# A change to a kernel

A Trainium2 kernel in Tile for eight cores. Each change is traced through the code before it is run; then its result is given, and at the end why.

## The inputs

From the reference program:

~~~python
kernel_name = 'mk_adaln_d1_jaxref_r8_56bee1'
~~~

The reference program's inputs, by name, type and shape, before any split over the cores:

~~~text
L0_attn_x: bfloat16 [1, 2048, 256]
L0_attn_q_w: bfloat16 [256, 256]
L0_attn_k_w: bfloat16 [256, 256]
L0_attn_v_w: bfloat16 [256, 256]
L0_attn_g_w: bfloat16 [256, 256]
L0_attn_out_w: bfloat16 [256, 256]
L0_attn_fc1_w: bfloat16 [256, 1024]
L0_attn_fc1_b: bfloat16 [1024]
L0_attn_fc2_w: bfloat16 [1024, 256]
L0_attn_fc2_b: bfloat16 [256]
L0_attn_retn_norm_w: bfloat16 [256]
L0_attn_final_norm_w: bfloat16 [256]
L0_ffn_gate_w: bfloat16 [16, 256]
L0_ffn_expert_gate_up: bfloat16 [16, 352, 256]
L0_ffn_expert_down: bfloat16 [16, 256, 176]
L0_ffn_shared_gate_up: bfloat16 [1408, 256]
L0_ffn_shared_down: bfloat16 [256, 704]
L0_ffn_shared_gate_vec: bfloat16 [1, 256]
L0_c: bfloat16 [1, 256]
L0_wmod: bfloat16 [256, 1536]
~~~

## The kernel

This version passes the check below.

~~~python
import contextlib
import numpy as np
import ml_dtypes
import concourse.bass as bass
import concourse.tile as tile
from concourse import mybir
AF = mybir.ActivationFunctionType
ALU = mybir.AluOpType
AX = mybir.AxisListType
BF = mybir.dt.bfloat16
F32 = mybir.dt.float32
ALL8 = ("core_a", "core_b", "hbm")
GROUPS = [list(range(8))]
H, DH, T, EPS = 16, 16, 256, 1e-5
def input_shard_spec():
    return {
        "L0_attn_x": (None, ALL8, None),
        "L0_ffn_expert_gate_up": (ALL8, None, None),
        "L0_ffn_expert_down": (ALL8, None, None),
        "L0_ffn_shared_down": (None, ALL8),
    }
def _constants():
    bf = ml_dtypes.bfloat16
    gam = 1.0 - 2.0 ** (-5.0 - np.arange(H, dtype=np.float64))
    angle = 1.0 / 10000.0 ** np.linspace(0.0, 1.0, DH // 2)
    angle = np.concatenate([angle, angle])
    pos = np.arange(2048, dtype=np.float64)
    cos = np.cos(pos[:, None] * angle)
    sin = np.sin(pos[:, None] * angle)
    sgn = np.where(np.arange(DH) < DH // 2, -1.0, 1.0)
    loc = pos % T
    vdec = 0.25 * gam[None, :] ** (-loc[:, None])
    s = (1.0 - gam[None, :] ** (pos[:, None] + 1)) / (1.0 - gam[None, :])
    invf2 = s * gam[None, :] ** (-2.0 * loc[:, None]) / 16.0
    def shard(t):
        return np.ascontiguousarray(t.reshape(8, 2, 128, 32).transpose(0, 2, 1, 3).reshape(8, 128, 64))
    tab = shard(np.concatenate([vdec, invf2], axis=1)).astype(np.float32)
    cs = shard(np.concatenate([cos, sin * sgn], axis=1)).astype(bf).view(np.float32)
    ws = np.zeros((8, 128, 256))
    for r in range(8):
        for rp in range(r):
            for h in range(H):
                for d in range(DH):
                    ws[r, rp * 16 + d, (h // 8) * 128 + (h % 8) * 16 + d] = gam[h] ** (T * (r - rp))
    mine = np.concatenate([tab, cs, np.ascontiguousarray(ws.astype(bf)).view(np.float32)], axis=2)
    ident = np.eye(128)
    causal = (np.arange(128)[None, :] >= np.arange(128)[:, None]).astype(np.float64)
    bd = np.zeros((128, 136))
    for h in range(8):
        bd[h * 16:(h + 1) * 16, h * 17:(h + 1) * 17] = 1.0
    common = np.ascontiguousarray(np.concatenate([ident, causal, bd], axis=1).astype(bf)).view(np.float32)
    qm = np.zeros((128, 2), np.float32)
    par = (np.arange(128) // 16) % 2
    qm[:, 0] = par == 0
    qm[:, 1] = par == 1
    common = np.concatenate([common, qm], axis=1)
    return (np.ascontiguousarray(mine), np.ascontiguousarray(common))
def kernel(tc, ins, outs):
    with tc.manual_schedule():
        _body(tc, ins, outs)
def _body(tc, ins, outs):
    nc = tc.nc
    out = outs[0]
    mine_np, common_np = _constants()
    mine_d = nc.inline_tensor(mine_np, name="c_mine")
    common_d = nc.inline_tensor(common_np, name="c_common")
    def I(n):
        return ins[n]
    def row(n):
        return I(n).rearrange("(a n) -> a n", a=1)
    with tc.sbuf_pool(name="w", bufs=1) as P, tc.sbuf_pool(name="t2", bufs=2) as P2, \
            tc.sbuf_pool(name="t8", bufs=16) as P8, tc.tile_pool(name="dr", bufs=1, space=bass.MemoryType.DRAM) as PD, \
            tc.psum_pool(name="ptp", bufs=2) as PT, tc.psum_pool(name="pmm", bufs=4) as PM, \
            tc.psum_pool(name="pacc", bufs=2) as PA, contextlib.ExitStack() as stack:
        def psT(shape, name, dt=BF):
            return PT.tile(shape, dt, name=name, tag="tp")
        def psM(shape, name):
            return PM.tile(shape, F32, name=name, tag="mm")
        def psA(shape, name):
            return PA.tile(shape, F32, name=name, tag="acc")
        def load(eng, dst, src):
            return eng.dma_start(out=dst, in_=src)
        TT, TS, STT = nc.vector.tensor_tensor, nc.vector.tensor_scalar, nc.vector.scalar_tensor_tensor
        ACT = nc.scalar.activation
        MM = nc.tensor.matmul
        PLT = nc.gpsimd.tensor_tensor
        I32 = mybir.dt.int32
        R2 = range(2)
        def after(b, a):
            tc.add_manual_dep(b.ins, a.ins.name, mybir.DependencyInfo(mybir.DependencyClass.NoSync, mybir.DependencyReason.DATA),
                              reason="order")
        wz = P.tile([128, 512], BF, name="wz")
        nc.vector.memset(wz[:], 0.0)
        ones = P.tile([128, 128], BF, name="ones")
        nc.vector.memset(ones[:], 1.0)
        rows = P.tile([1, 768], BF, name="rows")
        x = P.tile([128, 2, 256], BF, name="x")
        load(nc.sync, x[:], I("L0_attn_x")[0].rearrange("(i p) e -> p i e", p=128))
        load(nc.scalar, rows[:, 0:256], I("L0_c")[:, :])
        load(nc.gpsimd, rows[:, 256:512], row("L0_attn_retn_norm_w"))
        load(nc.gpsimd, rows[:, 512:768], row("L0_attn_final_norm_w"))
        nc.scalar.preload_act_table(AF.Silu)
        wmod = P.tile([128, 2, 1536], BF, name="wmod")
        wm = I("L0_wmod").rearrange("(k p) n -> p k n", p=128)
        load(nc.sync, wmod[:, :, 0:512], wm[:, :, 0:512])
        common = P.tile([128, 198], F32, name="common")
        load(nc.sync, common[:], common_d[:, :])
        cb16 = common[:, 0:196].bitcast(BF)
        ident, causal, bdm = cb16[:, 0:128], cb16[:, 128:256], cb16[:, 256:392]
        qm = common[:, 196:198]
        w4 = P.tile([128, 2, 1024], BF, name="w4")
        for n, nm in enumerate(["q", "k", "v", "g"]):
            load(nc.sync, w4[:, :, n * 256:(n + 1) * 256], I("L0_attn_%s_w" % nm).rearrange("(k p) n -> p k n", p=128))
        pid = nc.sync.partition_id()
        cm = P.tile([128, 224], F32, name="cm")
        load(nc.sync, cm[:], mine_d[bass.ds(pid, 1)].rearrange("a p c -> (a p) c"))
        tab = cm[:, 0:64].rearrange("p (i c) -> p i c", i=2)
        cs = cm[:, 64:96].bitcast(BF).rearrange("p (i c) -> p i c", i=2)
        ws = cm[:, 96:224].bitcast(BF)
        egu = I("L0_ffn_expert_gate_up").rearrange("e (g f) h -> (e g) f h", g=2)
        guA = P.tile([128, 4, 256], BF, name="guA")
        load(nc.sync, guA[:], egu[:, 0:128, :].rearrange("q f h -> f q h"))
        guB = P.tile([96, 2, 256], BF, name="guB")
        for e in R2:
            load(nc.sync, guB[48 * e:48 * e + 48], egu[2 * e:2 * e + 2, 128:176, :].rearrange("g f h -> f g h"))
        shg = P.tile([88, 2, 256], BF, name="shg")
        load(nc.sync, shg[:], I("L0_ffn_shared_gate_up").rearrange("(g f) h -> f g h", g=2)[bass.ds(pid * 88, 88)])
        load(nc.sync, wmod[:, :, 512:1536], wm[:, :, 512:1536])
        wout = P.tile([128, 2, 256], BF, name="wout")
        load(nc.sync, wout[:], I("L0_attn_out_w").rearrange("(k p) n -> p k n", p=128))
        fc1 = P.tile([128, 2, 1024], BF, name="fc1")
        load(nc.sync, fc1[:], I("L0_attn_fc1_w").rearrange("(k p) n -> p k n", p=128))
        fc2 = P.tile([128, 8, 256], BF, name="fc2")
        dn = P.tile([128, 4, 176], BF, name="dn")
        shd = P.tile([128, 2, 88], BF, name="shd")
        b1r = P.tile([128, 1024], BF, name="b1r")
        nc.gpsimd.memset(b1r[:], 0.0)
        b2r = P.tile([1, 256], BF, name="b2r")
        gw = P.tile([17, 256], BF, name="gw")
        def late_loads():
            load(nc.gpsimd, b1r[0:1], row("L0_attn_fc1_b"))
            load(nc.gpsimd, dn[:], I("L0_ffn_expert_down").rearrange("e (b p) i -> p (e b) i", p=128))
            load(nc.gpsimd, shd[:], I("L0_ffn_shared_down").rearrange("(b p) i -> p b i", p=128))
            load(nc.gpsimd, b2r[:], row("L0_attn_fc2_b"))
            load(nc.gpsimd, gw[0:16], I("L0_ffn_gate_w")[:, :])
            load(nc.gpsimd, gw[16:17], I("L0_ffn_shared_gate_vec")[:, :])
        mhalf = P.tile([128, 2], F32, name="mhalf")
        nc.vector.memset(mhalf[:], -0.5)
        tiny = P.tile([128, 1], F32, name="tiny")
        nc.vector.memset(tiny[:], 1e-30)
        h0 = P.tile([128, 2, 257], F32, name="h0")
        nc.vector.memset(h0[:, :, 256:257], float(16.0 * np.sqrt(EPS)))
        x1s = P.tile([128, 2, 257], F32, name="x1s")
        nc.vector.memset(x1s[:, :, 256:257], float(16.0 * np.sqrt(EPS)))
        r8 = P.tile([128, 2, 8], F32, name="r8")
        nc.vector.memset(r8[:], -3.0e38)
        mine2 = P.tile([96, 2, 256], BF, name="mine2")
        nc.vector.memset(mine2[64:96, 1, :], 0.0)
        mine = P.tile([128, 4, 448], BF, name="mine")
        nc.vector.memset(mine[:, :, 440:448], 0.0)
        dummy = psM([128, 512], "dummy")
        for j in range(5):
            MM(dummy[:], lhsT=wz[:, 0:128], rhs=wz[:], start=True, stop=True)
        sall = P.tile([128, 272], BF, name="sall")
        wall = P.tile([128, 8, 4, 448], BF, name="wall")
        dall = P.tile([128, 8, 512], BF, name="dall")
        rall = P.tile([128, 6, 512], BF, name="rall")
        every = [P.tile([128, 8, 256], BF, name="every")]
        ev1 = [P.tile([128, 8, 128], BF, name="ev%d" % i) for i in R2]
        cc = stack.enter_context(tc.collective(
            replica_groups=GROUPS, shared_outs=[sall[:], wall[:], dall[:], rall[:], every[0][:], ev1[0][:], ev1[1][:]], sems=8))
        def transpose2(p, src):
            for k in R2:
                nc.tensor.transpose(p[:, k, :], src[:, k * 128:(k + 1) * 128], ident)
        PC = nc.vector.tensor_copy
        mv = P.tile([128, 2, 2], F32, name="mv1")
        sts = [P2.tile([128, 6], F32, name="l1st") for i in R2]
        for i in R2:
            nc.vector.bn_stats(sts[i][:], x[:, i, :])
        for i in R2:
            nc.vector.bn_aggr(mv[:, i, :], sts[i][:])
        ve = P.tile([128, 2], F32, name="ve1")
        TS(ve[:], mv[:, :, 1], EPS, None, op0=ALU.add)
        rs1 = P.tile([128, 2], F32, name="rs1")
        PLT(rs1[:], ve[:], mhalf[:], op=ALU.pow)
        late_loads()
        pcb = psM([128, 2, 128], "pcb")
        for k in R2:
            MM(pcb[:, k, :], lhsT=rows[:, k * 128:(k + 1) * 128], rhs=ones[0:1], start=(k == 0), stop=(k == 1), skip_group_check=True)
        scb = P.tile([128, 2, 128], BF, name="scb")
        ACT(scb[:], pcb[:], AF.Silu)
        dummy = psM([128, 512], "dummy")
        for j in range(3):
            MM(dummy[:], lhsT=wz[:, 0:128], rhs=wz[:], start=True, stop=True)
        xh = P.tile([128, 2, 256], BF, name="xh")
        for i in R2:
            TS(xh[:, i, :], x[:, i, :], mv[:, i, 0:1], rs1[:, i:i + 1], op0=ALU.subtract, op1=ALU.mult)
        pc = psM([128, 8], "modc")
        for n in range(4):
            for k in R2:
                MM(pc[:, n:n + 1], lhsT=wmod[:, k, n * 128:(n + 1) * 128], rhs=scb[:, k, 0:1],
                   start=(n == 0 and k == 0), stop=False, skip_group_check=True)
        for n in range(4):
            MM(pc[:, 4 + n:5 + n], lhsT=rows[:, 256 + n * 128:384 + n * 128], rhs=ones[0:1, 0:1], start=False, stop=(n == 3),
               skip_group_check=True)
        xts = []
        for i in R2:
            p = psT([128, 2, 128], "xhT")
            transpose2(p, xh[:, i, :])
            xts.append(p)
        pr = psM([128, 512], "modr")
        for k in R2:
            MM(pr[:], lhsT=scb[:, k, :], rhs=wmod[:, k, 0:512], start=(k == 0), stop=(k == 1))
        mc = P.tile([128, 8], F32, name="mc")
        PC(mc[:], pc[:])
        ab = P.tile([128, 4], F32, name="ab")
        STT(ab[:, 0:2], mc[:, 2:4], 1.0, mc[:, 4:6], op0=ALU.add, op1=ALU.mult)
        TT(ab[:, 2:4], mc[:, 0:2], mc[:, 4:6], op=ALU.mult)
        hT = P.tile([128, 2, 2, 128], BF, name="hT")
        qkb = P.tile([128, 2, 32, 2, 8], BF, name="qkb")
        qk = P.tile([128, 2, 512], BF, name="qk")
        vv = P.tile([128, 2, 16, 17], BF, name="vv")
        sg = P.tile([128, 2, 256], BF, name="sg")
        rst = P.tile([128, 2], F32, name="rst")
        rsq = P.tile([128, 2], F32, name="rsq")
        ss1 = P.tile([128, 2], F32, name="ss1")
        invf = P.tile([128, 2, 16], F32, name="invf")
        pqk, pvg = [], []
        for k in R2:
            TS(hT[:, 0, k, :], xts[0][:, k, :], ab[:, k:k + 1], ab[:, 2 + k:3 + k], op0=ALU.mult, op1=ALU.add)
            ACT(hT[:, 1, k, :], xts[1][:, k, :], AF.Identity, bias=ab[:, 2 + k:3 + k], scale=ab[:, k:k + 1])
        for i in R2:
            pq = psA([128, 512], "pqk")
            for k in R2:
                MM(pq[:], lhsT=hT[:, i, k, :], rhs=w4[:, k, 0:512], start=(k == 0), stop=(k == 1))
            pqk.append(pq)
        for i in R2:
            pv = psM([128, 512], "pvg")
            for k in R2:
                MM(pv[:], lhsT=hT[:, i, k, :], rhs=w4[:, k, 512:1024], start=(k == 0), stop=(k == 1))
            pvg.append(pv)
        def mod_s(i):
            STT(h0[:, i, 0:256], pr[:, 256:512], 1.0, xh[:, i, :], op0=ALU.add, op1=ALU.mult)
        def mod_a(i):
            TT(h0[:, i, 0:256], h0[:, i, 0:256], pr[:, 0:256], op=ALU.add)
        def evac_qk(i):
            nc.scalar.copy(qkb[:, i], pqk[i][:].rearrange("p (h j a) -> p h a j", h=32, a=2))
        def rms1(i):
            junk = P2.tile([128, 257], BF, name="junk")
            ACT(junk[:], h0[:, i, :], AF.Square, scale=1.0 / 16.0, accum_out=ss1[:, i:i + 1])
            PLT(rst[:, i:i + 1], ss1[:, i:i + 1], mhalf[:, 0:1], op=ALU.pow)
            nc.gpsimd.tensor_scalar(vv[:, i, :, 16], tab[:, i, 0:16], rst[:, i:i + 1], None, op0=ALU.mult)
        def rotary(i):
            q4 = qkb[:, i]
            m1 = P2.tile([128, 32, 16], BF, name="m1")
            m2 = P2.tile([128, 32, 2, 8], BF, name="m2")
            TT(m1[:], q4.rearrange("p h a j -> p h (a j)"), cs[:, i, 0:16].unsqueeze(1).to_broadcast([128, 32, 16]), op=ALU.mult)
            for par in R2:
                TT(m2[:, :, par, :], q4[:, :, 1 - par, :],
                   cs[:, i, 16 + par * 8:24 + par * 8].unsqueeze(1).to_broadcast([128, 32, 8]), op=ALU.mult)
            yield
            nc.vector.reciprocal(rsq[:, i:i + 1], ss1[:, i:i + 1])
            TT(qk[:, i, :], m1[:].rearrange("p h d -> p (h d)"), m2[:].rearrange("p h a j -> p (h a j)"), op=ALU.add)
            vdr = P2.tile([128, 16], F32, name="vdr")
            TS(vdr[:], tab[:, i, 0:16], rsq[:, i:i + 1], None, op0=ALU.mult)
            yield
            TT(vv[:, i, :, 0:16], pvg[i][:, 0:256].rearrange("p (h d) -> p h d", d=16),
               vdr[:].unsqueeze(2).to_broadcast([128, 16, 16]), op=ALU.mult)
            yield
        def silu_g(i):
            ACT(sg[:, i, :], pvg[i][:, 256:512], AF.Silu, scale=rst[:, i:i + 1])
        def wide(k, g):
            pt = psT([128, 448], "wT")
            for e in R2:
                nc.tensor.transpose(pt[:, e * 128:(e + 1) * 128], guA[:, 2 * e + g, k * 128:(k + 1) * 128], ident)
            nc.tensor.transpose(pt[:, 256:352], guB[:, g, k * 128:(k + 1) * 128], ident[0:96, 0:96])
            nc.tensor.transpose(pt[:, 352:440], shg[:, g, k * 128:(k + 1) * 128], ident[0:88, 0:88])
            return pt
        def wide_out(k, g, pt):
            nc.scalar.copy(mine[:, k * 2 + g, 0:440], pt[:, 0:440])
        evac_qk(0)
        mod_s(0)
        mod_a(0)
        mod_s(1)
        rms1(0)
        evac_qk(1)
        rot = [rotary(0), rotary(1)]
        next(rot[0])
        mod_a(1)
        silu_g(0)
        rms1(1)
        for i in R2:
            nc.gpsimd.tensor_scalar(invf[:, i, :], tab[:, i, 16:32], ss1[:, i:i + 1], None, op0=ALU.mult)
        next(rot[0])
        next(rot[0])
        next(rot[1])
        next(rot[1])
        pS = psA([16, 16, 17], "pS")
        qeos = [P2.tile([128, 2, 2, 128], BF, name="qeo") for i in R2]
        kTs = [P2.tile([128, 2, 128], BF, name="kT") for i in R2]
        As = [P2.tile([128, 4, 2, 2, 128], BF, name="A") for i in R2]
        po = [None, None]
        def state(i):
            for h in range(16):
                MM(pS[:, h, :], lhsT=qk[:, i, 256 + h * 16:272 + h * 16], rhs=vv[:, i, h, :],
                   start=(i == 0 and h == 0), stop=(i == 1 and h == 15), skip_group_check=True)
        def qkT(i):
            pt = psT([128, 4, 128], "qkT")
            for b in range(4):
                nc.tensor.transpose(pt[:, b, :], qk[:, i, b * 128:(b + 1) * 128], ident)
            return pt
        def score_mm(i, pr_):
            psc = psM([128, 2, 2, 128], "psc")
            for hf in R2:
                MM(psc[:, hf], lhsT=kTs[i][32 * pr_:32 * pr_ + 32, hf, :], rhs=qeos[i][32 * pr_:32 * pr_ + 32, hf, :, :],
                   start=(hf == 0), stop=(hf == 1), tile_position=(32 * pr_, 0), skip_group_check=True)
            return psc
        def score(i, pr_, eng):
            mask(i, pr_, eng, score_mm(i, pr_))
        def mask(i, pr_, eng, psc):
            A = As[i]
            if eng == "v":
                TT(A[:, pr_].rearrange("p a b c -> p (a b) c"), psc[:].rearrange("p a b c -> p (a b) c"),
                   causal.unsqueeze(1).to_broadcast([128, 4, 128]), op=ALU.mult)
            else:
                araw = P2.tile([128, 4, 128], BF, name="araw")
                nc.scalar.copy(araw[:], psc[:].rearrange("p a b c -> p (a b) c"))
                nc.gpsimd.affine_select(A[:, pr_].rearrange("p a b c -> p (a b) c"), araw[:], pattern=[[0, 4], [1, 128]],
                                        compare_op=ALU.is_ge, fill=0.0, base=0, channel_multiplier=-1)
        def av(i, pr_):
            if po[i] is None:
                po[i] = psA([128, 16, 17], "po")
            for hf in R2:
                for par in R2:
                    h = hf * 8 + pr_ * 2 + par
                    MM(po[i][:, h, :], lhsT=As[i][:, pr_, hf, par, :], rhs=vv[:, i, h, :], start=(pr_ == 0 and hf == 0 and par == 0),
                       stop=False, skip_group_check=True)
        def carry(i, st, last):
            for hf in R2:
                dst = po[i][:, hf * 8:hf * 8 + 8, :].rearrange("p h c -> p (h c)")
                for par in R2:
                    MM(dst, lhsT=qeos[i][:, hf, par, :], rhs=st[:, hf, :], start=False, stop=last and hf == 1 and par == 1,
                       skip_group_check=True)
        def warm(n, ps=None):
            d = psT([128, 512], "warm", F32) if ps is None else ps([128, 512], "warm")
            for j in range(n):
                MM(d[:], lhsT=wz[:, 0:128], rhs=wz[:], start=True, stop=True)
        TSQ = lambda i, a, pt: TS(qeos[i][:, :, a, :], pt[:, 0:2, :], qm[:, a:a + 1], None, op0=ALU.mult)
        ASQ = lambda i, a, pt: ACT(qeos[i][:, :, a, :], pt[:, 0:2, :], AF.Copy, scale=qm[:, a:a + 1])
        pt = qkT(0)
        nc.scalar.copy(kTs[0][:], pt[:, 2:4, :])
        ASQ(0, 0, pt)
        ASQ(0, 1, pt)
        silu_g(1)
        next(rot[1])
        state(0)
        p00 = score_mm(0, 0)
        p01 = score_mm(0, 1)
        p02 = score_mm(0, 2)
        mask(0, 0, "v", p00)
        mask(0, 1, "a", p01)
        pt = qkT(1)
        state(1)
        nc.scalar.copy(kTs[1][:], pt[:, 2:4, :])
        ASQ(1, 0, pt)
        ASQ(1, 1, pt)
        smine = P.tile([16, 272], BF, name="smine")
        PC(smine[:], pS[:].rearrange("p h c -> p (h c)"))
        nc.vector.memset(fc2[:, 0, 0:1], 0.0)
        inc = cc.remote_dma_broadcast_einops(sall[:], smine[:], remote_sem=cc.sems[0], repeat="R p f -> S (R p) f")
        cc.wait_inc(cc.sems[0], inc, acquire=[sall[:]])
        load(nc.sync, fc2[:], I("L0_attn_fc2_w").rearrange("(k p) n -> p k n", p=128))
        mask(0, 2, "v", p02)
        score(0, 3, "a")
        score(1, 0, "v")
        score(1, 1, "a")
        pc2 = psT([128, 6], "modc2", F32)
        for n, blk in enumerate([6, 7, 8, 9, 10, 11]):
            for k in R2:
                MM(pc2[:, n:n + 1], lhsT=wmod[:, k, blk * 128:(blk + 1) * 128], rhs=scb[:, k, 0:1],
                   start=(n == 0 and k == 0), stop=(n == 5 and k == 1), skip_group_check=True)
        av(0, 0)
        mc2 = P.tile([128, 6], F32, name="mc2")
        PC(mc2[:], pc2[:])
        av(0, 2)
        av(0, 1)
        bd0 = P.tile([128, 2, 136], BF, name="bd0")
        pb = psT([128, 2, 136], "pbd0", F32)
        for hf in R2:
            MM(pb[:, hf, :], lhsT=qk[:, 0, 256 + hf * 128:384 + hf * 128],
               rhs=vv[:, 0, hf * 8:hf * 8 + 8, :].rearrange("p h c -> p (h c)"), start=(hf == 0), stop=(hf == 1), skip_group_check=True)
        TT(bd0[:], pb[:], bdm.unsqueeze(1).to_broadcast([128, 2, 136]), op=ALU.mult)
        score(1, 2, "v")
        score(1, 3, "a")
        av(0, 3)
        bds = P.tile([128, 2, 136], BF, name="bds")
        pb = psT([128, 2, 136], "pbds", F32)
        for hf in R2:
            MM(pb[:, hf, :], lhsT=ws[:, hf * 128:(hf + 1) * 128], rhs=sall[:, hf * 136:(hf + 1) * 136], start=(hf == 0), stop=(hf == 1),
               skip_group_check=True)
        TT(bds[:], pb[:], bdm.unsqueeze(1).to_broadcast([128, 2, 136]), op=ALU.mult)
        w0 = wide(0, 0)
        wide_out(0, 0, w0)
        carry(0, bds, True)
        w1 = wide(0, 1)
        ab2 = P.tile([128, 2], F32, name="ab2")
        TS(ab2[:], mc2[:, 2:4], 1.0, None, op0=ALU.add)
        gbc = P.tile([128, 2], F32, name="gbc")
        sgn = P.tile([128, 2], F32, name="sgn")
        TS(sgn[:], mc2[:, 4:6], 0.0, 2.0, op0=ALU.is_ge, op1=ALU.mult)
        STT(gbc[:], mc2[:, 4:6], -1.0, mc2[:, 4:6], op0=ALU.mult, op1=ALU.max)
        TS(sgn[:], sgn[:], 1.0, None, op0=ALU.subtract)
        STT(gbc[:], gbc[:], 0.25, sgn[:], op0=ALU.max, op1=ALU.mult)
        av(1, 0)
        carry(1, bd0, False)
        av(1, 2)
        av(1, 1)
        av(1, 3)
        carry(1, bds, True)
        pg = psM([128, 256], "modg")
        for k in R2:
            MM(pg[:], lhsT=scb[:, k, :], rhs=wmod[:, k, 512:768], start=(k == 0), stop=(k == 1))
        osg = P.tile([128, 2, 256], BF, name="osg")
        ys = [P2.tile([128, 256], BF, name="y") for i in R2]
        yT = P.tile([128, 2, 2, 128], BF, name="yT")
        def norm(i):
            o3 = osg[:, i, :].rearrange("p (h d) -> p h d", d=16)
            sq = P2.tile([128, 16, 17], F32, name="sq")
            ACT(sq[:], po[i][:], AF.Square, scale=0.25)
            nc.scalar.copy(o3, po[i][:, :, 0:16])
            PLT(osg[:, i, :], osg[:, i, :], sg[:, i, :], op=ALU.mult)
            yield
            a = P2.tile([128, 16], F32, name="na")
            nc.vector.tensor_reduce(a[:], sq[:, :, 0:16], axis=AX.X, op=ALU.add)
            den = P2.tile([128, 16], F32, name="nden")
            TT(den[:], sq[:, :, 16], invf[:, i, :], op=ALU.max)
            yield
            STT(a[:], den[:], 16.0 * EPS, a[:], op0=ALU.mult, op1=ALU.add)
            yield
            y = P2.tile([128, 16], F32, name="ny")
            t = P2.tile([128, 16], F32, name="nt")
            TS(t[:].bitcast(I32), a[:].bitcast(I32), 1, None, op0=ALU.logical_shift_right)
            yield
            TS(y[:].bitcast(I32), t[:].bitcast(I32), -1.0, 1597463007.0, op0=ALU.mult, op1=ALU.add)
            yield
            for s_ in R2:
                TT(t[:], y[:], y[:], op=ALU.mult)
                yield
                STT(t[:], t[:], -0.5, a[:], op0=ALU.mult, op1=ALU.mult)
                yield
                STT(y[:], t[:], 1.5, y[:], op0=ALU.add, op1=ALU.mult)
                yield
            TT(ys[i][:].rearrange("p (h d) -> p h d", d=16), o3, y[:].unsqueeze(2).to_broadcast([128, 16, 16]), op=ALU.mult)
            yield
        def send_wall(k):
            inc = cc.remote_dma_broadcast_einops(wall[:, :, 2 * k:2 * k + 2].rearrange("p r a f -> p r (a f)"),
                                                 mine[:, 2 * k:2 * k + 2].rearrange("p a f -> p (a f)"),
                                                 remote_sem=cc.sems[1 + k], repeat="R p f -> S p R f")
            cc.wait_inc(cc.sems[1 + k], inc, acquire=[wall[:, :, 2 * k:2 * k + 2]])
        pf = [[None, None], [None, None]]
        def bias1(i):
            for hf in R2:
                pf[i][hf] = psM([128, 4, 128], "pf1")
                for f4 in range(4):
                    f = hf * 4 + f4
                    MM(pf[i][hf][:, f4, :], lhsT=b1r[:, f * 128:(f + 1) * 128], rhs=ones[:], start=(f4 == 0), stop=False,
                       skip_group_check=True)
        dns = P.tile([128, 4, 128], BF, name="dns")
        dnr = P.tile([128, 2, 2, 48], BF, name="dnr")
        shs = P.tile([128, 2, 88], BF, name="shs")
        def scale_dn(b):
            d4 = dn[:].rearrange("p (e b) j -> p e b j", e=2)[:, :, b, :]
            nc.gpsimd.tensor_scalar(dns[:].rearrange("p (e b) j -> p e b j", e=2)[:, :, b, :], d4[:, :, 0:128], gbc[:, b:b + 1],
                                    None, op0=ALU.mult)
            yield
            nc.gpsimd.tensor_scalar(dnr[:, b], d4[:, :, 128:176], gbc[:, b:b + 1], None, op0=ALU.mult)
            yield
            nc.gpsimd.tensor_scalar(shs[:, b, :], shd[:, b, :], gbc[:, b:b + 1], None, op0=ALU.mult)
            yield
        sd0, sd1 = scale_dn(0), scale_dn(1)
        n0, n1 = norm(0), norm(1)
        pxs, xn, base = [], [], [None, None]
        rs3 = P.tile([128, 2], F32, name="rs3")
        gar = P.tile([128, 256], F32, name="gar")
        grb = P.tile([128, 256], BF, name="grb")
        b2g = P.tile([1, 256], BF, name="b2g")
        grr = P.tile([128, 4, 12, 128], BF, name="grr")
        dmine = P.tile([128, 512], BF, name="dmine")
        def spill(q):
            nc.gpsimd.tensor_copy(grr[:, q].rearrange("p t (r c) -> p t r c", c=16),
                                  wall[:, :, q, 256:448].rearrange("p r (t c) -> p t r c", c=16))
        def basis(i):
            base[i] = P2.tile([128, 256], F32, name="base")
            PLT(base[i][:], x1s[:, i, 0:256], gar[:], op=ALU.mult)
            PLT(base[i][:], base[i][:], x[:, i, :], op=ALU.add)
        def down_T():
            pt = psT([128, 4, 128], "wT")
            for q in range(4):
                nc.tensor.transpose(pt[:, q, :], dns[:, q, :], ident)
            nc.scalar.copy(dmine[:], pt[:].rearrange("p q c -> p (q c)"))
            pt = psT([96, 2, 2, 128], "wT")
            for b in R2:
                nc.tensor.transpose(pt[:, 0, b, :], dnr[:, b].rearrange("p e j -> p (e j)"), ident)
                nc.tensor.transpose(pt[0:88, 1, b, :], shs[:, b, :], ident)
            nc.scalar.copy(mine2[:, 0, :], pt[:, 0].rearrange("p b c -> p (b c)"))
            nc.scalar.copy(mine2[0:88, 1, :], pt[0:88, 1].rearrange("p b c -> p (b c)"))
        def send_down():
            i1 = cc.remote_dma_broadcast_einops(dall[:], dmine[:], remote_sem=cc.sems[3], repeat="R p f -> S p R f")
            cc.wait_inc(cc.sems[3], i1, acquire=[dall[:]])
            i2 = cc.remote_dma_broadcast_einops(rall[:], mine2[:].rearrange("p a c -> p (a c)"), remote_sem=cc.sems[4],
                                                repeat="R (j p) f -> S (R p) j f", sizes={"p": 16})
            cc.wait_inc(cc.sems[4], i2, acquire=[rall[:]])
        def attn_out(i):
            pt = psT([128, 2, 128], "yT")
            transpose2(pt, ys[i])
            nc.scalar.copy(yT[:, i], pt[:])
            yield
            px = psA([128, 256], "px")
            for k in R2:
                MM(px[:], lhsT=yT[:, i, k, :], rhs=wout[:, k, :], start=(k == 0), stop=(k == 1))
            pxs.append(px)
            yield
        def resid(i):
            TT(x1s[:, i, 0:256], pxs[i][:], h0[:, i, 0:256], op=ALU.add)
            junk = P2.tile([128, 257], BF, name="junk")
            ss = P2.tile([128, 1], F32, name="ss3")
            ACT(junk[:], x1s[:, i, :], AF.Square, scale=1.0 / 16.0, accum_out=ss[:])
            PLT(rs3[:, i:i + 1], ss[:], mhalf[:, 0:1], op=ALU.pow)
        def rms3(i):
            n = P2.tile([128, 256], BF, name="xn")
            TS(n[:], x1s[:, i, 0:256], rs3[:, i:i + 1], None, op0=ALU.mult)
            xn.append(n)
        fc2g = P.tile([128, 8, 256], BF, name="fc2g")
        def fold2(f):
            TT(fc2g[:, f:f + 2, :], fc2[:, f:f + 2, :], grb[:].unsqueeze(1).to_broadcast([128, 2, 256]), op=ALU.mult)
        xnT = P.tile([128, 2, 2, 128], BF, name="xnT")
        def xnTp(i):
            pt = psT([128, 2, 128], "xnT")
            transpose2(pt, xn[i])
            for k in R2:
                TS(xnT[:, i, k, :], pt[:, k, :], mc[:, 6 + k:7 + k], None, op0=ALU.mult)
        ge = P.tile([128, 2, 8, 128], BF, name="ge")
        p2s = []
        def ffn1(i, hfs=R2):
            for hf in hfs:
                for f4 in range(4):
                    f = hf * 4 + f4
                    for k in R2:
                        MM(pf[i][hf][:, f4, :], lhsT=fc1[:, k, f * 128:(f + 1) * 128], rhs=xnT[:, i, k, :],
                           start=False, stop=(f4 == 3 and k == 1), skip_group_check=True)
                ACT(ge[:, i, hf * 4:hf * 4 + 4, :], pf[i][hf][:], AF.Gelu_apprx_tanh)
        def ffn2(i):
            p2 = psA([128, 256], "p2")
            MM(p2[:], lhsT=ones[0:1], rhs=b2g[:], start=True, stop=False)
            for f in range(8):
                MM(p2[:], lhsT=ge[:, i, f, :], rhs=fc2g[:, f, :], start=False, stop=(f == 7))
            p2s.append(p2)
        xo = P.tile([128, 2, 256], F32, name="xo")
        xh2 = P.tile([128, 2, 256], BF, name="xh2")
        h2T = P.tile([128, 2, 2, 128], BF, name="h2T")
        mv2 = P.tile([128, 2, 2], F32, name="mv2")
        rs2 = P.tile([128, 2], F32, name="rs2")
        def ln2(i):
            TT(xo[:, i, :], p2s[i][:], base[i][:], op=ALU.add)
            yield
            st = P2.tile([128, 6], F32, name="l2st")
            nc.vector.bn_stats(st[:], xo[:, i, :])
            yield
            nc.vector.bn_aggr(mv2[:, i, :], st[:])
            yield
            ve2 = P2.tile([128, 1], F32, name="ve2")
            TS(ve2[:], mv2[:, i, 1:2], EPS, None, op0=ALU.add)
            PLT(rs2[:, i:i + 1], ve2[:], mhalf[:, 0:1], op=ALU.pow)
            yield
            TS(xh2[:, i, :], xo[:, i, :], mv2[:, i, 0:1], rs2[:, i:i + 1], op0=ALU.subtract, op1=ALU.mult)
            yield
        def x2T(i):
            pt = psT([128, 2, 128], "x2T")
            transpose2(pt, xh2[:, i, :])
            for k in R2:
                if i == 0:
                    TS(h2T[:, i, k, :], pt[:, k, :], ab2[:, k:k + 1], mc2[:, k:k + 1], op0=ALU.mult, op1=ALU.add)
                else:
                    ACT(h2T[:, i, k, :], pt[:, k, :], AF.Identity, bias=mc2[:, k:k + 1], scale=ab2[:, k:k + 1])
        lgp = [None, None]
        def logits(i):
            lgp[i] = psA([128, 17], "lg")
            for k in R2:
                MM(lgp[i][:], lhsT=h2T[:, i, k, :], rhs=gT[:, k, :], start=(k == 0), stop=(k == 1))
        next(n0)
        wide_out(0, 1, w1)
        send_wall(0)
        nc.scalar.preload_act_table(AF.Gelu_apprx_tanh)
        for _ in n0:
            pass
        next(sd0)
        next(n1)
        next(sd0)
        next(sd0)
        pt = psT([128, 2, 18], "gT")
        for k in R2:
            nc.tensor.transpose(pt[:, k, 0:17], gw[:, k * 128:(k + 1) * 128], ident[0:17, 0:17])
        gT = P.tile([128, 2, 17], BF, name="gT")
        nc.scalar.copy(gT[:], pt[:, :, 0:17])
        gsg = P.tile([128, 256], F32, name="gsg")
        ACT(gsg[:], pg[:], AF.Sign, bias=tiny[:])
        bias1(0)
        w10 = wide(1, 0)
        a0, a1 = attn_out(0), attn_out(1)
        next(a0)
        gab = P.tile([128, 256], F32, name="gab")
        ACT(gab[:], pg[:], AF.Abs)
        wide_out(1, 0, w10)
        next(a0)
        wide_out(1, 1, wide(1, 1))
        send_wall(1)
        bias1(1)
        for _ in range(4):
            next(n1)
        STT(gar[:], gab[:], 0.25, gsg[:], op0=ALU.max, op1=ALU.mult)
        resid(0)
        for _ in range(3):
            next(n1)
        PC(grb[:], gar[:])
        for _ in range(3):
            next(n1)
        warm(3)
        rms3(0)
        xnTp(0)
        warm(1)
        next(n1)
        basis(0)
        for _ in range(3):
            next(sd1)
        ffn1(0, (0,))
        next(a1)
        ffn1(0, (1,))
        next(a1)
        for f in range(0, 8, 2):
            fold2(f)
        TT(b2g[:], b2r[:], gar[0:1, :], op=ALU.mult)
        resid(1)
        rms3(1)
        ffn2(0)
        basis(1)
        xnTp(1)
        ffn1(1)
        l0, l1 = ln2(0), ln2(1)
        for _ in range(4):
            next(l0)
        down_T()
        nc.scalar.preload_act_table(AF.Silu)
        next(l0)
        x2T(0)
        ffn2(1)
        logits(0)
        spill(0)
        send_down()
        fin = P.tile([128, 2, 256], BF, name="fin")
        cwb = P.tile([128, 2, 19, 128], BF, name="cwb")
        cwd = [PD.tile([17, 128], BF, name="cwd%d" % i) for i in R2]
        cwTs = [P2.tile([17, 128], BF, name="cwT") for i in R2]
        groups = [("f", r) for r in range(0, 8, 2)] + [("r", 0), ("r", 3), ("s", 0), ("s", 3)]
        def route(i):
            lgs = P2.tile([128, 17], F32, name="lgs")
            PC(lgs[:], lgp[i][:])
            yield
            t8 = P2.tile([128, 8], F32, name="t8")
            nc.vector.max(t8[:], lgs[:, 0:16])
            zz = P2.tile([128, 17], F32, name="zz")
            PC(zz[:, 16:17], lgs[:, 16:17])
            yield
            TS(zz[:, 0:16], lgs[:, 0:16], t8[:, 0:1], None, op0=ALU.subtract)
            th = P2.tile([128, 17], F32, name="th")
            ACT(th[:], zz[:], AF.Tanh, scale=0.5)
            PC(r8[:, i, 0:4], t8[:, 0:4])
            yield
            mr = P2.tile([128, 16], F32, name="mr")
            nc.vector.match_replace(mr[:], r8[:, i, :], lgs[:, 0:16], 3.0e38)
            yield
            om = P2.tile([128, 16], F32, name="om")
            TS(om[:], th[:, 0:16], -1.0, 1.0, op0=ALU.mult, op1=ALU.add)
            msk = P2.tile([128, 16], F32, name="msk")
            TS(msk[:], mr[:], 2.9e38, None, op0=ALU.is_ge)
            yield
            nc.vector.reciprocal(om[:], om[:])
            cw = P2.tile([128, 17], BF, name="cw")
            TS(cw[:, 16:17], th[:, 16:17], 0.5, 0.5, op0=ALU.mult, op1=ALU.add)
            yield
            STT(om[:], th[:, 0:16], 1.0, om[:], op0=ALU.add, op1=ALU.mult)
            yield
            dl = P2.tile([128, 16], F32, name="dl")
            s4 = P2.tile([128, 1], F32, name="s4")
            nc.vector.tensor_tensor_reduce(dl[:], om[:], msk[:], op0=ALU.mult, op1=ALU.add, scale=1.0, scalar=0.0, accum_out=s4[:])
            yield
            nc.vector.reciprocal(s4[:], s4[:])
            yield
            TS(cw[:, 0:16], dl[:], s4[:], None, op0=ALU.mult)
            yield cw
        def spread_T(i, cw):
            pt = psT([17, 128], "cwT")
            nc.tensor.transpose(pt[:], cw[:], ident)
            return pt
        def spread(i, pt):
            nc.scalar.copy(cwTs[i][:], pt[:])
            eng = nc.sync if i == 0 else nc.gpsimd
            eng.dma_start(out=cwd[i][:, :], in_=cwTs[i][:])
            flat = cwd[i][:, :].rearrange("e t -> (e t)")
            eng.dma_start(out=cwb[:, i, 0:17, :].rearrange("p e t -> p (e t)"), in_=flat.unsqueeze(0).to_broadcast([128, 2176]))
            eng.dma_start(out=cwb[:, i, 17:19, :].rearrange("p e t -> p (e t)"),
                          in_=flat[0:2048].rearrange("(r c) -> r c", r=8).unsqueeze(1).to_broadcast([8, 16, 256]))
        hhs, sus, accs, cnts = {}, {}, {}, [[0, 0], [0, 0]]
        def gate_up(n_):
            i, (kind, a) = n_ // 8, groups[n_ % 8]
            n = 4 if kind == "f" else 3
            pgu = [psM([128, 4, 128], "pg%d" % g) for g in R2]
            for g in R2:
                for t in range(n):
                    for k in R2:
                        if kind == "f":
                            l = wall[:, a + t // 2, k * 2 + g, (t % 2) * 128:(t % 2) * 128 + 128]
                        else:
                            l = grr[:, k * 2 + g, (0 if kind == "r" else 6) + a + t, :]
                        MM(pgu[g][:, t, :], lhsT=l, rhs=h2T[:, i, k, :], start=(t == 0 and k == 0),
                           stop=(t == n - 1 and k == 1), skip_group_check=True)
            yield
            sl = P2.tile([128, 4, 128], BF, name="sl")
            ACT(sl[:, 0:n], pgu[0][:, 0:n], AF.Silu)
            yield
            su = P8.tile([128, 4, 128], BF, name="su")
            TT(su[:, 0:n], sl[:, 0:n], pgu[1][:, 0:n], op=ALU.mult)
            sus[n_] = su
            yield
        def weigh(n_):
            i, (kind, a) = n_ // 8, groups[n_ % 8]
            n = 4 if kind == "f" else 3
            hh = sus[n_]
            if kind == "f":
                c = cwb[:, i, 2 * a:2 * a + 4, :]
            else:
                ci = 16 if kind == "s" else (17 if a == 0 else 18)
                c = cwb[:, i, ci:ci + 1, :].to_broadcast([128, 3, 128])
            TT(hh[:, 0:n], sus[n_][:, 0:n], c, op=ALU.mult)
            hhs[n_] = hh
        def down(n_, cols=(0, 1)):
            i, (kind, a) = n_ // 8, groups[n_ % 8]
            if i not in accs:
                accs[i] = [psA([128, 128], "macc%d" % c) if c == 0 else PT.tile([128, 128], F32, name="macc1", tag="tp") for c in R2]
            n = 4 if kind == "f" else 3
            for c in cols:
                for t in range(n):
                    if kind == "f":
                        o = (t % 2) * 256 + c * 128
                        w = dall[:, a + t // 2, o:o + 128]
                    else:
                        o = (0 if kind == "r" else 256) + c * 128
                        w = rall[:, a + t, o:o + 128]
                    MM(accs[i][c][:], lhsT=hhs[n_][:, t, :], rhs=w, start=(cnts[i][c] == 0), stop=(cnts[i][c] == 27))
                    cnts[i][c] += 1
        def finish(i, cols=(0, 1)):
            z = 0 if len(cols) == 2 else 1
            for c in cols:
                TT(fin[:, i, c * 128:c * 128 + 128], accs[i][c][:], xo[:, i, c * 128:c * 128 + 128], op=ALU.add)
            sl_ = slice(cols[0] * 128, cols[-1] * 128 + 128)
            dst, src = (every[0][:], fin[:, 0, :]) if i == 0 else (ev1[cols[0]][:], fin[:, 1, sl_])
            sem = cc.sems[5 + i + cols[0]]
            inc = cc.remote_dma_broadcast_einops(dst, src, remote_sem=sem, repeat="R p f -> S p R f")
            cc.wait_inc(sem, inc, acquire=[dst])
            nc.sync.dma_start(out=out[0].rearrange("(r i p) h -> i p r h", p=128, i=2)[i][:, :, sl_], in_=dst)
        rt = [route(0), route(1)]
        cws = [None, None]
        def steps(i, n):
            for _ in range(n):
                v = next(rt[i], None)
                cws[i] = v if v is not None else cws[i]
        gu = [gate_up(n_) for n_ in range(16)]
        def go(*a):
            for n_ in a:
                next(gu[n_], None)
        go(0)
        next(l1)
        steps(0, 2)
        next(l1)
        go(0)
        go(1)
        steps(0, 1)
        next(l1)
        next(l1)
        go(0)
        steps(0, 3)
        go(1, 1, 2)
        next(l1)
        steps(0, 4)
        go(2, 2, 3)
        pcw = spread_T(0, cws[0])
        go(3)
        x2T(1)
        spread(0, pcw)
        go(3)
        spill(1)
        spill(2)
        spill(3)
        go(4)
        logits(1)
        go(4, 4)
        steps(1, 3)
        go(5, 5, 5)
        steps(1, 3)
        go(6, 6, 6)
        steps(1, 6)
        go(7, 7, 7)
        go(8)
        pcw = spread_T(1, cws[1])
        spread(1, pcw)
        go(8, 8)
        go(9, 9, 9)
        for k in range(3):
            weigh(k)
        dq = 0
        for n_, c in zip(range(10, 16), (3, 3, 2, 2, 2, 1)):
            go(n_)
            for k in range(c):
                down(dq)
                dq += 1
                if dq == 8:
                    finish(0)
            go(n_, n_)
            nxt = {10: 6, 11: 8, 12: 10, 13: 12, 14: 15, 15: 16}[n_]
            for k in range(dq, nxt):
                if k not in hhs:
                    weigh(k)
        while dq < 13:
            down(dq)
            dq += 1
        for c in R2:
            for k in range(13, 16):
                down(k, (c,))
            finish(1, (c,))
~~~

## The check

Each version is built for the chip and then run in the instruction-level simulator with its race detector on. The run must end, and the outputs must be finite and agree with the reference within bounds. A version can fail by a data race, a semaphore race, a deadlock, NaN or inf, wrong values, a read of memory that it has not written, or a refusal by the build. The simulator fills memory that was never written with NaN and refuses most reads of bytes that still belong to an earlier tile. Tile gives a tile its slot at its first write; tiles of one tag take their slots in the order in which the code first writes them, while other ready work may be reordered; a deadlock over slots is found when the kernel is built.

## Change 1, to the kernel above

~~~diff
--- before.py
+++ after.py
@@ -166,9 +166,9 @@
         dall = P.tile([128, 8, 512], BF, name="dall")
         rall = P.tile([128, 6, 512], BF, name="rall")
         every = [P.tile([128, 8, 256], BF, name="every")]
-        ev1 = [P.tile([128, 8, 128], BF, name="ev%d" % i) for i in R2]
+        ev1 = P.tile([128, 8, 256], BF, name="ev")
         cc = stack.enter_context(tc.collective(
-            replica_groups=GROUPS, shared_outs=[sall[:], wall[:], dall[:], rall[:], every[0][:], ev1[0][:], ev1[1][:]], sems=8))
+            replica_groups=GROUPS, shared_outs=[sall[:], wall[:], dall[:], rall[:], every[0][:], ev1[:]], sems=8))
         def transpose2(p, src):
             for k in R2:
                 nc.tensor.transpose(p[:, k, :], src[:, k * 128:(k + 1) * 128], ident)
@@ -578,10 +578,12 @@
             pt = psT([128, 2, 128], "x2T")
             transpose2(pt, xh2[:, i, :])
             for k in R2:
+                yield
                 if i == 0:
                     TS(h2T[:, i, k, :], pt[:, k, :], ab2[:, k:k + 1], mc2[:, k:k + 1], op0=ALU.mult, op1=ALU.add)
                 else:
                     ACT(h2T[:, i, k, :], pt[:, k, :], AF.Identity, bias=mc2[:, k:k + 1], scale=ab2[:, k:k + 1])
+            yield
         lgp = [None, None]
         def logits(i):
             lgp[i] = psA([128, 17], "lg")
@@ -651,7 +653,8 @@
         down_T()
         nc.scalar.preload_act_table(AF.Silu)
         next(l0)
-        x2T(0)
+        for _ in x2T(0):
+            pass
         ffn2(1)
         logits(0)
         spill(0)
@@ -706,7 +709,9 @@
             eng = nc.sync if i == 0 else nc.gpsimd
             eng.dma_start(out=cwd[i][:, :], in_=cwTs[i][:])
             flat = cwd[i][:, :].rearrange("e t -> (e t)")
-            eng.dma_start(out=cwb[:, i, 0:17, :].rearrange("p e t -> p (e t)"), in_=flat.unsqueeze(0).to_broadcast([128, 2176]))
+            for a, b in ((0, 8), (8, 17)):
+                eng.dma_start(out=cwb[:, i, a:b, :].rearrange("p e t -> p (e t)"),
+                              in_=flat[a * 128:b * 128].unsqueeze(0).to_broadcast([128, (b - a) * 128]))
             eng.dma_start(out=cwb[:, i, 17:19, :].rearrange("p e t -> p (e t)"),
                           in_=flat[0:2048].rearrange("(r c) -> r c", r=8).unsqueeze(1).to_broadcast([8, 16, 256]))
         hhs, sus, accs, cnts = {}, {}, {}, [[0, 0], [0, 0]]
@@ -758,15 +763,15 @@
                     MM(accs[i][c][:], lhsT=hhs[n_][:, t, :], rhs=w, start=(cnts[i][c] == 0), stop=(cnts[i][c] == 27))
                     cnts[i][c] += 1
         def finish(i, cols=(0, 1)):
-            z = 0 if len(cols) == 2 else 1
             for c in cols:
                 TT(fin[:, i, c * 128:c * 128 + 128], accs[i][c][:], xo[:, i, c * 128:c * 128 + 128], op=ALU.add)
             sl_ = slice(cols[0] * 128, cols[-1] * 128 + 128)
-            dst, src = (every[0][:], fin[:, 0, :]) if i == 0 else (ev1[cols[0]][:], fin[:, 1, sl_])
+            dst = (every[0] if i == 0 else ev1)[:, :, sl_]
             sem = cc.sems[5 + i + cols[0]]
-            inc = cc.remote_dma_broadcast_einops(dst, src, remote_sem=sem, repeat="R p f -> S p R f")
+            inc = cc.remote_dma_broadcast_einops(dst, fin[:, i, sl_], remote_sem=sem, repeat="R p f -> S p R f")
             cc.wait_inc(sem, inc, acquire=[dst])
-            nc.sync.dma_start(out=out[0].rearrange("(r i p) h -> i p r h", p=128, i=2)[i][:, :, sl_], in_=dst)
+            if cols[-1] == 1:
+                nc.sync.dma_start(out=out[0].rearrange("(r i p) h -> i p r h", p=128, i=2)[i], in_=(every[0] if i == 0 else ev1)[:])
         rt = [route(0), route(1)]
         cws = [None, None]
         def steps(i, n):
@@ -785,48 +790,62 @@
         go(1)
         steps(0, 1)
         next(l1)
+        go(0)
         next(l1)
-        go(0)
-        steps(0, 3)
+        steps(0, 2)
         go(1, 1, 2)
+        steps(0, 2)
+        go(2, 2, 3)
+        steps(0, 2)
+        go(3)
         next(l1)
-        steps(0, 4)
-        go(2, 2, 3)
+        steps(0, 1)
+        go(3)
+        go(4)
         pcw = spread_T(0, cws[0])
-        go(3)
-        x2T(1)
+        xt1 = x2T(1)
+        next(xt1)
+        go(4)
         spread(0, pcw)
-        go(3)
+        next(xt1)
         spill(1)
         spill(2)
         spill(3)
         go(4)
+        go(5, 5)
+        next(xt1)
+        go(5)
+        go(6, 6, 6)
         logits(1)
-        go(4, 4)
-        steps(1, 3)
-        go(5, 5, 5)
-        steps(1, 3)
-        go(6, 6, 6)
-        steps(1, 6)
-        go(7, 7, 7)
+        go(7, 7)
+        steps(1, 2)
+        go(7)
+        steps(1, 1)
+        go(8, 8)
+        steps(1, 2)
         go(8)
+        steps(1, 2)
+        go(9, 9)
+        steps(1, 1)
+        go(9)
+        steps(1, 2)
+        go(10)
         pcw = spread_T(1, cws[1])
+        go(10)
         spread(1, pcw)
-        go(8, 8)
-        go(9, 9, 9)
+        go(10)
+        go(11, 11, 11)
         for k in range(3):
             weigh(k)
         dq = 0
-        for n_, c in zip(range(10, 16), (3, 3, 2, 2, 2, 1)):
-            go(n_)
+        for n_, c in zip(range(12, 16), (3, 3, 2, 3)):
             for k in range(c):
                 down(dq)
                 dq += 1
                 if dq == 8:
                     finish(0)
-            go(n_, n_)
-            nxt = {10: 6, 11: 8, 12: 10, 13: 12, 14: 15, 15: 16}[n_]
-            for k in range(dq, nxt):
+            go(n_, n_, n_)
+            for k in range(dq, {12: 6, 13: 8, 14: 11, 15: 16}[n_]):
                 if k not in hhs:
                     weigh(k)
         while dq < 13:
~~~

### Trace

1. The diff, hunk by hunk.
 - `ev1` changes from two `[128, 8, 128]` BF tiles to one `[128, 8, 256]` tile in pool `w`. `shared_outs` goes from seven entries to six.
 - `x2T` becomes a generator with a yield before each k and one at the end. It touches tag "tp", `h2T`, `ab2` and `mc2`.
 - The `x2T(0)` call becomes a loop that drains the generator.
 - In `spread`, the broadcast of 17 rows into `cwb` becomes two DMAs, rows 0:8 and 8:17.
 - In `finish`, `dst` becomes a column slice of `every[0]` or `ev1`, `z` goes, and the output DMA runs only when `cols[-1] == 1`. Semaphores 5, 6 and 7 are involved.
 - The closing sequence of `go`, `steps`, `next(l1)`, `spill`, `logits`, `weigh` and `down` is reordered, and the loop starts at 12 instead of 10. Tags "mm", "tp", "acc", `sl` and `su` are involved, as are `grr`, `h2T` and `cwb`.

2. `ev1` space and registration. Two tiles of 8*128*2 = 2048 bytes become one of 8*256*2 = 4096 bytes, so there is no growth. `shared_outs=[..., every[0][:], ev1[:]]` registers the whole tile. Is a strided slice of a registered tile a usable destination? `send_wall` already writes `wall[:, :, 2 * k:2 * k + 2]` as `p r (a f)`, which is 8 strided rows, and acquires that same slice. The new `ev1[:, :, sl_]` has the same form: 128 partitions, 8 rows, 128 columns. It closes.

3. `finish` semaphores and reads.
 - `finish(0)` has `cols=(0, 1)`, so `sl_` is 0:256, the semaphore is `cc.sems[5]`, and the output DMA runs.
 - `finish(1, (0,))` uses `cc.sems[6]` and slice 0:128, with no output DMA.
 - `finish(1, (1,))` uses `cc.sems[7]` and slice 128:256, then the output DMA reads all of `ev1`.

 Could that DMA read the first half before it lands? `cc.wait_inc(sem, inc, acquire=[dst])` has been written for both halves by then, and the read overlaps both acquired regions, so it depends on both waits. Each semaphore serves one broadcast. The output shapes agree: `[128, 8, 256]` on both sides for each i. No fault.

4. `x2T` as a generator. The first `next` writes `pt` by two transposes and stops at k=0. The second writes `h2T[:, i, 0, :]`, and the third writes `h2T[:, i, 1, :]` and stops at the last yield. `for _ in x2T(0)` drains it before `logits(0)`. `xt1` gets three `next` calls, the last after `go(5, 5)`, and `logits(1)` comes after `go(6, 6, 6)`. The first reader of `h2T[:, 1]` among the gate matmuls is `go(8, 8)`, later still. Its source `xh2[:, 1]` is the fifth `next(l1)`: the calls fall after `go(0)`, after `steps(0, 2)`, after `steps(0, 1)`, after the added `go(0)`, and after `go(3)`. That makes five, all before `xt1 = x2T(1)`. It closes.

5. `cwb` split. a=0, b=8 gives 1024 elements; a=8, b=17 gives `flat[1024:2176]`, 1152 elements. Together they cover the former 2176. Rows 17:19 are still written by the third DMA. All three read `cwd[i]` after its write and are visible to Tile as DRAM tile reads. `weigh` slices rows 0:4, 4:8, 8:12, 12:16 and 16, 17, 18, all of them written. No fault.

6. `route` counts. The generator has ten yields, the tenth `yield cw`. `steps(0, ...)` totals 2+1+2+2+2+1 = 10 before `spread_T(0, cws[0])`. `steps(1, ...)` totals 2+1+2+2+1+2 = 10 before `spread_T(1, cws[1])`. Both `cws` entries are set.

7. "mm" slots: two per `gate_up`, four in all, so it is enough for group n that group n-2 has made its third step. `go(2)` starts after the third `go(0)`. `go(3)` starts after `go(1, 1)` and `go(4)` after `go(2, 2)`. `go(5, 5)` starts after the third of 3, and `go(10)` after the third of 8. From 11 on each group runs its three steps together. No slot waits on a later release.

8. "tp" and "acc" slots. The "tp" order is `cwT` for 0, `x2T` for 1, `cwT` for 1, `macc1` for 0, `macc1` for 1. Each takes the slot of the tile two before it, whose last reader (`spread(0)`, the third `next(xt1)`, `spread(1)`) is already emitted. The "acc" order is `lg` 0, `lg` 1, `macc0` 0, `macc0` 1, and each `lg` was copied by `PC(lgs[:], ...)`. It closes.

9. The down loop. Before it, `weigh` covers 0 to 2. n_=12 does down 0–2 and weighs 3–5. n_=13 does down 3–5 and weighs 6–7. n_=14 does down 6–7, then `finish(0)`, and weighs 8–10. n_=15 does down 8–10 and weighs 11–15. Then down 11 and 12, and 13–15 per column. Each `hhs` entry exists before its `down`. The count per column is 4*4+4*3 = 28, which matches `cnts == 27` as last.

10. Are `grr` reads still after the spills? `groups` is four "f" entries, then `("r", 0)` at index 4. So `gate_up(4)` takes `l = grr[:, k * 2 + g, (0 if kind == "r" else 6) + a + t, :]`, with k*2+g running over 0, 2 (for g=0) and 1, 3 (for g=1), t over 0..2. Its first step issues every one of those matmuls before its first yield.

11. Who writes those bytes? Only `spill(q)` writes `grr[:, q]`. `spill(0)` runs after `logits(0)`. In the new sequence group 3 gets its steps in `go(2, 2, 3)`, `go(3)` and `go(3)`, and the next line is `go(4)`, its first step. Then come `spread_T(0, ...)`, `next(xt1)`, `go(4)` (the Silu), `spread(0, pcw)`, `next(xt1)`, and only then `spill(1)`, `spill(2)`, `spill(3)`. In the earlier sequence the three spills stood before the first `go(4)`.

12. Can reordering rescue the read? The matmuls are traced before the spills, so Tile sees the later GpSimd copies as writes after reads and makes them wait for the matmuls. The matmuls have no writer of `grr[:, 1]`, `grr[:, 2]` or `grr[:, 3]` to wait for. `grr` is a single tile in a `bufs=1` pool with its own name, and nothing sets its planes 1 to 3 to a value earlier: no memset names it. So 3 of its 4 q-planes are unwritten when TensorE loads them as weights, on every schedule.

13. What the read returns: memory never written, which the simulator fills with NaN. `pgu[0]` would take NaN through `grr[:, 2]` and `pgu[1]` through planes 1 and 3, then `su`, the accumulators and the output. Group 5 and later start after the spills and are sound.

14. Weighing. Slots, semaphores, counts and the merged `ev1` hold. The one fault is certain: the first `go(4)` reads `grr` planes 1 to 3 before `spill(1)` to `spill(3)` write them. The forecast is failure by a read of never-written memory; the closest other label for the same event is the NaN that this fill carries on.

Verdict before the run: it reads memory that it has not written, or goes out of bounds (chance of passing: 3 in 100).

### Result

The version read memory that it had not written, or went out of bounds.

~~~text
concourse.bass_interp.WorkerFailure: Worker process crashed during simulation: 1 (exit code 1), 2 (exit code 1), 3 (exit code 1), 4 (exit code 1), 5 (exit code 1), 7 (exit code 1), 8 (exit code 1)
Worker 1 raised RuntimeError: Attempt to read data for sbuf tensor grr_512 (id: 92) accessed memory that's uninitialized
(The other workers' errors are in this exception's `raised`, and on stderr.)
~~~

## Trying a fix

Steps 10 to 13 found this fault. Worker 1's message names the SBUF tensor grr_512, which is `grr`; its uninitialized bytes are planes 1 to 3, read by the first `go(4)`. The repair must trace `spill(1)` to `spill(3)` before that call.

~~~diff
--- before.py
+++ after.py
@@ -802,4 +802,7 @@
         steps(0, 1)
         go(3)
+        spill(1)
+        spill(2)
+        spill(3)
         go(4)
         pcw = spread_T(0, cws[0])
@@ -809,7 +812,4 @@
         spread(0, pcw)
         next(xt1)
-        spill(1)
-        spill(2)
-        spill(3)
         go(4)
         go(5, 5)
~~~

With `spill(0)` already traced, all four planes of `grr` have a writer before group 4, so its matmuls wait for GpSimd. The copies wait only for `wall`, whose sends come much earlier, and no slot or count changes. What the crash may have hidden is the later part: the strided halves of the merged `ev1` and the shorter down loop. Both were recounted and hold, which leaves a small risk. Chance of passing: 90 in 100.

The patched version passed the check.

The run confirms that the new order passes; it was not run on a chip. The patch cures the fault and keeps every other line of the change. It gives up the lead of group 4's first two steps over the spills; moving the first two `go(4)` calls behind them would be another mend (not run). "The copies wait only for `wall`" is too narrow: they also stand behind earlier GpSimd work in its queue.

## Why change 1 failed

Tile takes dependencies from the order in which the code writes the accesses, so a copy written after a read can only wait for it, never feed it. With that order, the check's refusal of unwritten memory decides the case. The original kernel's spills stood before its first `go(4)`. On a chip the matmuls would load whatever those SBUF bytes held, so group 4's gate and up products would be wrong (not run).

The trace in hindsight. The forecast was right. Steps 10 to 12 decided it. The message confirms the tensor but not the plane.

Step 13 says the read "returns" NaN and follows it to the output; the run stopped at the read itself, so that path was not reached.

The patched version bears out steps 3, 5, 7 and 9 for the simulator, since it keeps the lines they rest on.

To carry over. When a hand-ordered schedule moves the first step of a pipeline stage earlier, list every buffer that step reads and check that each plane's writer still stands before it in the code.
